# A change to a kernel

A Trainium2 kernel in raw Bass. Each change is traced through the code before it is run; then its result is given, and at the end why.

## The inputs

From the reference program:

~~~python
kernel_name = 'mk_gnn_resnorm_d4_gnn_r32_1d32cd'
~~~

The reference program's inputs, by name, type and shape:

~~~text
x: float32 [3125, 128]
src: int32 [50000]
dst: int32 [50000]
edge_attr_64: float32 [50000, 64]
edge_type_32: int32 [50000]
edge_type_8: int32 [50000]
edge_weight: float32 [50000]
node_type_16: int32 [3125]
L0_gnn_lin_neigh_w: float32 [3, 128, 128]
L0_gnn_lin_root_w: float32 [3, 128, 128]
L0_gnn_lin_root_b: float32 [3, 128]
L0_gnn_ln_w: float32 [3, 128]
L0_gnn_ln_b: float32 [3, 128]
L1_gnn_We1: float32 [64, 128]
L1_gnn_be1: float32 [128]
L1_gnn_We2: float32 [128, 128]
L1_gnn_be2: float32 [128]
L1_gnn_Wt: float32 [1, 128]
L1_gnn_bt: float32 [128]
L1_gnn_Wn1: float32 [256, 128]
L1_gnn_bn1: float32 [128]
L1_gnn_Wn2: float32 [128, 128]
L1_gnn_bn2: float32 [128]
L2_gnn_W1: float32 [8, 128, 128]
L2_gnn_Wl1: float32 [128, 128]
L2_gnn_b1: float32 [128]
L2_gnn_W2: float32 [8, 128, 128]
L2_gnn_Wl2: float32 [128, 128]
L2_gnn_b2: float32 [128]
L3_gnn_Wk: float32 [2, 16, 128, 128]
L3_gnn_Wq: float32 [2, 16, 128, 128]
L3_gnn_Wv: float32 [2, 16, 128, 128]
L3_gnn_Wa: float32 [2, 16, 128, 128]
L3_gnn_Watt: float32 [2, 8, 32, 16, 16]
L3_gnn_Wmsg: float32 [2, 8, 32, 16, 16]
L3_gnn_pri: float32 [2, 8, 32]
L3_gnn_skip: float32 [2, 16]
L3_gnn_ln_g: float32 [2, 128]
L3_gnn_ln_b: float32 [2, 128]
L3_gnn_ff_w: float32 [128, 128]
L3_gnn_ff_b: float32 [128]
~~~

## The kernel

This version passes the check below. Parts that the changes do not touch are left out, as marked.

~~~python
from contextlib import ExitStack
import itertools
import concourse.bass as bass
from concourse import mybir
ALU = mybir.AluOpType
ACT = mybir.ActivationFunctionType
AX = mybir.AxisListType
F32 = mybir.dt.float32
I32 = mybir.dt.int32
ds = bass.ds
P = 128
N = 3125
E = 50000
# ... lines 14 to 20 left out
U = 16
HALF = U // 2
QUADS = U // 4
TILES = 4 * -(-E // (4 * P))
STEPS = -(-(-(-E // P) + NB - 1) // U) * U
TRIPS = STEPS // U
ALL_QUADS = STEPS // 4
SHARE_TILES = 2 * 2 * ALL_QUADS
EDGE_TILES = -(-E // P)
TILE_QUADS = -(-EDGE_TILES // 4)
# ... lines 31 to 56 left out
        self.sem, self.base = sem, 0
    def at(self, count):
        return count + self.base
# ... lines 60 to 72 left out
    return 512 * k, min(NP, 512 * k + 512), range(4 * k, min(NB, 4 * k + 4))
def build(nc, A, out):
    ctx = ExitStack()
    with ctx:
        def sb(name, shape, dt=F32):
            return ctx.enter_context(nc.sbuf_tensor(name, shape, dt))
        def signal(name):
            return Signal(ctx.enter_context(nc.semaphore(name)))
        def dram(name, shape, dt=F32):
            return nc.dram_tensor(name, shape, dt, kind="Internal").ap()
        table = dram("table", [NP, H])
        table8 = dram("table8", [NP * R8, H])
        table32 = dram("table32", [TABLE_NODES * T32, 2 * H])
        edge_part = dram("edge_part", [SHARE_TILES, P, H])
        values = dram("values", [STEPS, P, H])
        col_rows = dram("col_rows", [ALL_QUADS, 4 * P])
        sorted_x = dram("sorted_x", [SORT_TILES * P, H])
        sorted_kvq = dram("sorted_kvq", [SORT_TILES * P, 3 * H])
        sorted_a = dram("sorted_a", [SORT_TILES * P, H])
        ident = sb("ident", [P, P])
        iota_row = sb("iota_row", [P, P])
        zeros = sb("zeros", [P, 512])
        ones = sb("ones", [P, P])
        shift = sb("shift", [P, 2, P])
        head_mask = sb("head_mask", [P, HEADS])
        blk_i = sb("blk_i", [P, STEPS + 4], I32)
        picks = sb("picks", [P, 2 * ALL_QUADS])
        members = sb("members", [P, 4, NB])
        slot_i = sb("slot_i", [P, STEPS + 4], I32)
        need_i = sb("need_i", [P, ALL_QUADS], I32)
        src_s = sb("src_s", [P, STEPS])
        dl_s = sb("dl_s", [P, STEPS])
        t32_s = sb("t32_s", [P, STEPS])
        t8_s = sb("t8_s", [P, STEPS])
        w_s = sb("w_s", [P, STEPS])
        dv_s = sb("dv_s", [P, STEPS])
        node_no = sb("node_no", [P, 1])
        idx_s = sb("idx_s", [P, STEPS], I32)
        rsum = sb("rsum", [P, NB])
        deg = sb("deg", [P, NB])
        Xn = sb("Xn", [P, NB, H])
        Lx = sb("Lx", [P, NB, H])
        work = sb("work", [P, 3 * NP])
        XT, HF = work[:, 0:NP], work[:, 2 * NP:3 * NP]
        Hn = work[:, NP:2 * NP].rearrange("p (b f) -> p b f", f=H)
        deep = work[:, NP:NP + 4 * DEEP * P].rearrange("p (u e) -> p u e", e=P)
        link = sb("link", [P, GSTEPS * P + 1])
        grown = sb("grown", [1, 4, P])
        pos_i = sb("pos_i", [P, NB], I32)
        tile_type = sb("tile_type", [P, SORT_TILES], I32)
        onehot = sb("onehot", [P, U, P])
        red = sb("red", [P, 4, NB])
        wts = sb("wts", [P, 6, H])
        vecs = sb("vecs", [P, 16])
        bc = sb("bc", [P, 2, H])
        brow = sb("brow", [1, H])
        arena = sb("arena", [P, 23936])
        ring = arena[:, 23936 - RING * 2 * H:23936]
        arena_at = nc.sbuf_base - 4 * 23936
        ring_at = arena_at + 4 * (23936 - RING * 2 * H)
        ps = ctx.enter_context(nc.psum_tensor("ps", [P, 8, 512], F32))
        acc, misc = ps[:, 0:7, :], ps[:, 7, :]
        accf = acc.rearrange("p a b -> p (a b)")
        acc_nodes = accf[:, 0:NP].rearrange("p (b f) -> p b f", f=H)
        iota_ps, spare = misc[:, 0:P], accf[:, NP:NP + NB]
        quad_sums = misc[0:ALL_QUADS, :]
        loaded = signal("loaded")
        stored = signal("stored")
        consts = signal("consts")
        vdone = signal("vdone")
        pdone = signal("pdone")
        idx_ready = signal("idx_ready")
        placed = signal("placed")
        weights_in = signal("weights_in")
# ... lines 147 to 152 stand in the diff
        quad_done = signal("quad_done")
        turned = signal("turned")
        evac = signal("evac")
        made = signal("made")
        copied = signal("copied")
        mixed = signal("mixed")
        centred = signal("centred")
        squared = signal("squared")
        varied = signal("varied")
        rooted = signal("rooted")
        scaled = signal("scaled")
        node_in = [signal(f"node_in{b}") for b in range(NB)]
        group_in = [signal(f"group_in{g}") for g in range(SORT_TILES // 4)]
        group_out = [signal(f"group_out{r}") for r in range(6)]
        rows_ready = signal("rows_ready")
        ring_in = [signal(f"ring_in{u}") for u in range(HALF)]
        ring_out = [signal(f"ring_out{u}") for u in range(U)]
        edge_out = [signal(f"edge_out{u}") for u in range(2)]
        row_in = [signal(f"row_in{r}") for r in range(QUADS)]
        cols_turned = signal("cols_turned")
        cols_copied = signal("cols_copied")
        cols_stored = signal("cols_stored")
        summed = signal("summed")
        totals_out = signal("totals_out")
        members_made = signal("members_made")
        produced = signal("produced")
        weighed = signal("weighed")
        paired = signal("paired")
        row_below, row_split = arena[0:CROWS, 0:NB], arena[0:CROWS, 32:32 + NB]
        rows_before = arena[:, 64:64 + NB]
        count_c, thr_c, base_c, dd_c = (arena[0:NB, 100 + r:101 + r] for r in range(4))
        split_below = arena[0:NB, 128:128 + CCOLS]
        count_d, base_d, dd_d = (arena[0:NB, 544 + 32 * r:544 + 32 * r + NB] for r in range(3))
        dd_w = arena[0:NB, 640:640 + P]
        reached = arena[0:NB, 1024:1024 + STEPS]
        split_rows, blk_ps, delta_ps = acc[0:NB, 5, 0:CCOLS], acc[:, 6, 0:STEPS], acc[:, 5, 0:STEPS]
        dst_i = Hn[0:CROWS, 0:4, :].rearrange("p a b -> p (a b)").bitcast(I32)[:, 0:CCOLS]
        dst_f = Hn[0:CROWS, 4:8, :].rearrange("p a b -> p (a b)")[:, 0:CCOLS]
        jrow_i = XT[:, 0:STEPS].bitcast(I32)
        jrow = XT[:, 512:512 + STEPS]
        blk_f = XT[:, 1024:1024 + STEPS]
        tile_f = XT[:, 1536:1536 + STEPS]
        blk128 = XT[:, 2048:2048 + STEPS]
        valid = XT[:, 2560:2560 + STEPS]
        sm = HF[:, 0:12 * 32].rearrange("p (a b) -> p a b", b=32)
        smi = HF[:, 512:512 + 64].bitcast(I32)
        slot_f, turn_f = HF[:, 1024:1024 + STEPS], HF[:, 1536:1536 + STEPS]
        chunk_i = HF[:, 600:604].bitcast(I32)
        chunk_f = HF[:, 604:608]
        start_f, n_f, first_f, last_f, tiles_f, base_f, delta_f, dd_f, thr = (sm[:, r, 0:NB + 1] for r in range(9))
        fields_i = Hn[:, 8:24, :].rearrange("p a b -> p (a b)")[0:TROWS, :].bitcast(I32).rearrange("p (c e k) -> p c e k", c=TCH, k=4)
        fields_f = Lx[:, 0:16, :].rearrange("p a b -> p (a b)")[0:TROWS, :].rearrange("p (c e k) -> p c e k", c=TCH, k=4)
        fields_w = Lx[:, 16:20, :].rearrange("p a b -> p (a b)")[0:TROWS, :].rearrange("p (c e) -> p c e", c=TCH)
        select = arena[0:TROWS, 12000:12000 + TCH * STEPS].rearrange("p (c s) -> p c s", c=TCH)
        dests = [src_s, dl_s, t32_s, t8_s, w_s]
        def col(ap):
            return ap.rearrange("(p a) -> p a", a=1)
        loads = itertools.count()
        def addresses(eng, source, base, first, top):
            regs = [eng.alloc_register(f"at_{next(loads)}") for c in range(source.shape[1])]
            eng.load(regs, source)
            return regs, [eng.snap(r, donate=True, min_val=base + 4 * first, max_val=base + 4 * top, guaranteed_mod_val=0, out_of_modulus=4) - base
                          for r in regs]
        def release(eng, regs):
            for r in regs:
                eng.free_register(r)
        def one_row(ap):
            return ap.rearrange("(a f) -> a f", a=1)
        def over_nodes(ap):
            return ap.partition_broadcast(P)
        lin_b = arena[:, 7680:7680 + 3 * H].rearrange("p (l f) -> p l f", l=L0)
        first_loads = [(wts[:, 0:3, :], A["L0_neigh"].rearrange("l f o -> f l o")),
                       (wts[:, 3:6, :], A["L0_root"].rearrange("l f o -> f l o")),
                       (bc[:, 0, :], over_nodes(A["L0_gnn_ln_w"][L0 - 1])), (bc[:, 1, :], over_nodes(A["L0_gnn_ln_b"][L0 - 1]))]
# ... lines 227 to 229 left out
        with nc.Block() as block:
# ... lines 231 to 290 left out
            def _(dve):
# ... lines 292 to 326 left out
                ch(dve.tensor_tensor(tiles_f[:, 0:NB], tiles_f[:, 0:NB], n_f[:, 0:NB], ALU.mult))
                ch(dve.tensor_tensor_scan(base_f[:, 0:NB], tiles_f[:, 0:NB], zeros[:, 0:NB], 0.0, ALU.add, ALU.add))
                ch(dve.tensor_tensor(base_f[:, 0:NB], base_f[:, 0:NB], tiles_f[:, 0:NB], ALU.subtract))
                ch(dve.tensor_tensor(delta_f[:, 0:NB], first_f[:, 0:NB], base_f[:, 0:NB], ALU.subtract))
                ch(dve.tensor_copy(dd_f[:, 0:1], delta_f[:, 0:1]))
                ch(dve.tensor_tensor(dd_f[:, 1:NB], delta_f[:, 1:NB], delta_f[:, 0:NB - 1], ALU.subtract))
                ch(dve.tensor_tensor(base_d, ident[0:NB, 0:NB], base_f[0:NB, 0:NB], ALU.mult))
                ch(dve.tensor_tensor(dd_d, ident[0:NB, 0:NB], dd_f[0:NB, 0:NB], ALU.mult))
                ch(dve.tensor_reduce(base_c, base_d, AX.X, ALU.add))
                ch(dve.tensor_reduce(dd_c, dd_d, AX.X, ALU.add))
                ch(dve.tensor_scalar(dd_w, ones[0:NB, :], dd_c, None, ALU.mult))
                dve.tensor_scalar(reached, jrow[0:NB, :], base_c, None, ALU.is_ge).then_inc(made.sem, 1)
                dve.wait_ge(turned.sem, 4)
                ch(dve.tensor_scalar(blk_f, blk_ps, 1.0, None, ALU.subtract))
                ch(dve.tensor_tensor(tile_f, jrow, delta_ps, ALU.add))
                ch(dve.tensor_scalar(valid, tile_f, float(TILES) - 0.5, None, ALU.is_lt))
                ch(dve.tensor_scalar(tile_f, tile_f, float(TILES - 1), None, ALU.min))
                for c in range(TCH):
                    inst = dve.tensor_scalar(select[:, c, :], tile_f[0:TROWS, :], chunk_f[0:TROWS, c:c + 1], None, ALU.is_equal)
                inst.then_inc(made.sem, 1)
                ch(dve.tensor_scalar(slot_f, tile_f, float(EDGE_TILES - 1), None, ALU.min))
                ch(dve.tensor_scalar(turn_f, slot_f, float(RING), None, ALU.is_ge))
                for r in range(2, -(-EDGE_TILES // RING)):
                    ch(dve.scalar_tensor_tensor(turn_f, slot_f, float(r * RING), turn_f, ALU.is_ge, ALU.add))
                ch(dve.scalar_tensor_tensor(turn_f, turn_f, -float(RING), slot_f, ALU.mult, ALU.add))
                ch(dve.tensor_scalar(turn_f, turn_f, float(8 * H), float(ring_at), ALU.mult, ALU.add))
                ch(dve.memset(slot_i[:, STEPS:STEPS + 4], ring_at))
                ch(dve.tensor_copy(slot_i[:, 0:STEPS], turn_f))
                ch(dve.tensor_scalar(slot_f, slot_f, 4.0, None, ALU.add))
                ch(dve.tensor_copy(need_i[:, :], slot_f.rearrange("p (n c) -> p n c", c=4)[:, :, 3]))
                ch(dve.tensor_scalar(need_i[:, :], need_i[:, :], 2, None, ALU.arith_shift_right))
                ch(dve.tensor_scalar(blk128, blk_f, float(P), None, ALU.mult))
                ch(dve.memset(blk_i[:, STEPS:STEPS + 4], PSUM_AT))
                ch(dve.tensor_scalar(blk_f, blk128, 4.0, float(PSUM_AT), ALU.mult, ALU.add))
                ch(dve.tensor_copy(blk_i[:, 0:STEPS], blk_f))
                for f, k in ((0, 5), (2, 6), (3, 7), (1, 8), (4, 9)):
                    dve.wait_ge(turned.sem, k)
                    cols = STEPS if f in (1, 4) else TILES
                    ch(dve.tensor_copy(dests[f][:, 0:cols], acc[:, f, 0:cols]))
                ch(dve.tensor_scalar(dv_s[:, :], dl_s[:, :], 1.0, None, ALU.add))
                ch(dve.tensor_tensor(dl_s[:, :], dl_s[:, :], blk128, ALU.subtract))
                ch(dve.scalar_tensor_tensor(valid, dl_s[:, :], 0.0, valid, ALU.is_ge, ALU.mult))
                ch(dve.scalar_tensor_tensor(valid, dl_s[:, :], float(P), valid, ALU.is_lt, ALU.mult))
                ch(dve.tensor_tensor(dv_s[:, :], dv_s[:, :], valid, ALU.mult))
                ch(dve.scalar_tensor_tensor(dl_s[:, :], dl_s[:, :], 1.0, valid, ALU.add, ALU.mult))
                ch(dve.tensor_scalar(dl_s[:, :], dl_s[:, :], 1.0, None, ALU.subtract))
                ch(dve.tensor_copy(idx_s[:, 0:TILES], src_s[:, 0:TILES]))
                ch.close()
        loaded.base, stored.base, consts.base, made.base, turned.base, mixed.base, copied.base = 16, 64, 10, 5, 9, 1, 1
        def onehots(dve, weight, after=None, iota=None, home=onehot):
            depth = home.shape[1] // 4
            if iota is None:
                iota = iota_row[:, :]
            else:
                ch = Chain(dve, vdone)
                ch(dve.tensor_copy(iota, iota_row[:, :]))
                ch.close()
            def body(i, first):
                for q in range(QUADS):
                    n = i * QUADS + q
                    j = i * U + 4 * q
                    at = 4 * (n % depth)
                    if n >= depth:
                        dve.wait_ge(quad_done.sem, quad_done.at(n - depth + 1))
                    if weight is None:
                        is_dst = dve.tensor_tensor(home[:, at:at + 4, :], iota.unsqueeze(1).to_broadcast([P, 4, P]),
                                                   dl_s[:, ds(j, 4)].unsqueeze(2).to_broadcast([P, 4, P]), ALU.is_equal)
                    else:
                        for c in range(4):
                            is_dst = dve.tensor_scalar(home[:, at + c, :], iota, dl_s[:, ds(j + c, 1)], weight[:, ds(j + c, 1)],
                                                       ALU.is_equal, ALU.mult)
                    is_dst.then_inc(onehot_ready.sem, 1)
                    if after is not None:
                        after(i, q, first)
            trips(dve, body)
# ... lines 402 to 408 stand in the diff
            for t in range(EDGE_TILES):
# ... lines 410 to 421 stand in the diff
            regs, places = addresses(pe, blk_i[0:1, j:j + n], PSUM_AT, 0, (NB - 1) * P)
            return regs, [v // 4 for v in places]
        def step_slots(eng, j, n=U, behind=(0,)):
            regs, places = addresses(eng, slot_i[0:1, j:j + n], arena_at, 23936 - RING * 2 * H, 23936 - 2 * H)
            columns = [[(v + 4 * b) // 4 for v in places] for b in behind]
            return (regs, *columns)
        def step_need(eng, n):
            return eng.value_load(need_i[0:1, ds(n, 1)], min_val=1, max_val=TILE_QUADS)
        totals_sb = XT[0:ALL_QUADS, 1024:1536]
        by_quad = XT[0:ALL_QUADS, 0:STEPS].rearrange("p (c n) -> p c n", c=4)
        quad_block = XT[0:ALL_QUADS, 512:516]
        def quad_total(pe, n):
            mm = pe.matmul(quad_sums, picks[:, ALL_QUADS - n:2 * ALL_QUADS - n], deep[:, 4 * (n % DEEP):4 * (n % DEEP) + 4, :].rearrange("p c e -> p (c e)"),
                           start=(n == 0), stop=(n == ALL_QUADS - 1), skip_group_check=True)
            if n == ALL_QUADS - 1:
                mm.then_inc(summed.sem, 1)
        def take_totals(act):
            act.wait_ge(summed.sem, summed.at(1))
            act.activation(totals_sb, quad_sums, ACT.Copy).then_inc(totals_out.sem, 1)
        def add_totals(pe):
            pe.wait_ge(totals_out.sem, totals_out.at(1))
            for c in range(4):
                pe.matmul(spare, totals_sb[:, c * P:(c + 1) * P], members[0:ALL_QUADS, c, :], start=(c == 0), stop=(c == 3), skip_group_check=True)
        def quad_members(dve):
            ch = Chain(dve, vdone)
            ch(dve.tensor_tensor(by_quad, blk_i[0:ALL_QUADS, 0:STEPS].rearrange("p (n c) -> p c n", c=4),
                                 ident[0:ALL_QUADS, 0:ALL_QUADS].unsqueeze(1).to_broadcast([ALL_QUADS, 4, ALL_QUADS]), ALU.mult))
            ch(dve.tensor_reduce(quad_block, by_quad, AX.X, ALU.add))
            ch(dve.tensor_scalar(quad_block, quad_block, -float(PSUM_AT), 1.0 / (4 * P), ALU.add, ALU.mult))
            ch(dve.tensor_tensor(members[0:ALL_QUADS, :, :], iota_row[0:ALL_QUADS, 0:NB].unsqueeze(1).to_broadcast([ALL_QUADS, 4, NB]),
                                 quad_block.unsqueeze(2).to_broadcast([ALL_QUADS, 4, NB]), ALU.is_equal))
            dve.sem_inc(members_made.sem, 1)
            ch.close()
        def totals_over():
            summed.base += 1
            totals_out.base += 1
        def release_steps(dve, n):
            need = step_need(dve, n)
            dve.wait_ge(onehot_ready.sem, onehot_ready.at(n + 1))
            dve.wait_ge(arrived.sem, need + arrived.base)
            dve.sem_inc(step_ready.sem, 1)
        def quad_pass_over():
            onehot_ready.base += ALL_QUADS
            quad_done.base += ALL_QUADS
        def gather_pass_over():
# ... lines 467 to 473 stand in the diff
                if row is None:
                    pe.matmul(accf[:, a:b], ident[:, :], zeros[:, 0:b - a], start=True, stop=False, skip_group_check=True)
                else:
                    pe.matmul(accf[:, a:b].rearrange("p (b f) -> p b f", f=H), ones[0:1, :],
                              row.unsqueeze(1).to_broadcast([1, len(blocks), H]), start=True, stop=False, skip_group_check=True)
        def turn_nodes(pe, source, need):
            for k in range(BANKS):
                need(k)
                for b in span(k)[2]:
                    mm = pe.transpose(accf[:, b * P:(b + 1) * P],
                                      source[:, b, :] if len(source.shape) == 3 else source[:, b * P:(b + 1) * P], ident[:, :])
                mm.then_inc(turned.sem, 1)
        def normalise(ch, dve, src, dst):
            mean, var = red[:, 0, :], red[:, 1, :]
            def over(v):
                return v.unsqueeze(2).to_broadcast([P, NB, H])
            ch(dve.tensor_reduce(mean, src, AX.X, ALU.add))
            ch(dve.tensor_scalar(mean, mean, 1.0 / H, None, ALU.mult))
            dve.tensor_tensor(dst, src, over(mean), ALU.subtract).then_inc(centred.sem, 1)
            dve.wait_ge(squared.sem, squared.at(1))
            ch(dve.tensor_reduce(var, arena[:, 0:NP].rearrange("p (b f) -> p b f", f=H), AX.X, ALU.add))
            dve.tensor_scalar(var, var, 1.0 / H, EPS, ALU.mult, ALU.add).then_inc(varied.sem, 1)
            dve.wait_ge(rooted.sem, rooted.at(1))
            ch(dve.reciprocal(var, var))
            return dve.tensor_tensor(dst, dst, over(var), ALU.mult)
        def normalise_act(act, dst):
            act.wait_ge(centred.sem, centred.at(1))
            act.activation(arena[:, 0:NP], dst.rearrange("p b f -> p (b f)"), ACT.Square).then_inc(squared.sem, 1)
            act.wait_ge(varied.sem, varied.at(1))
            act.activation(red[:, 1, :], red[:, 1, :], ACT.Sqrt).then_inc(rooted.sem, 1)
        def normalised():
            for s in (centred, squared, varied, rooted):
                s.base += 1
        def residual_norm_phase(prepare=None):
            with nc.Block() as block:
                @block.scalar
                def _(act):
                    normalise_act(act, Xn[:, :, :])
                @block.vector
                def _(dve):
                    ch = Chain(dve, vdone)
                    if prepare is not None:
                        prepare(ch, dve)
                    ch(normalise(ch, dve, Xn[:, :, :], Xn[:, :, :]))
                    ch.close()
            normalised()
        def load_phase_part(sp, loads):
            for dst_ap, src_ap in loads:
                sp.dma_start(dst_ap, src_ap).then_inc(loaded.sem, 16)
        def table_phase(src, scale=1.0, bias=0.0, loads=(), w=None, row=None, index=None):
            with nc.Block() as block:
                @block.sync
                def _(sp):
                    load_phase_part(sp, loads)
                    if w is not None:
                        sp.wait_ge(copied.sem, copied.at(BANKS))
                        sp.dma_start(table.rearrange("(b p) f -> p b f", p=P),
                                     HF[:, :].rearrange("p (b f) -> p b f", f=H)).then_inc(stored.sem, 16)
                        sp.wait_ge(stored.sem, stored.at(16))
                @block.tensor
                def _(pe):
                    turn_nodes(pe, src[:, :, :], lambda k: None)
                    if w is not None:
                        pe.wait_ge(loaded.sem, loaded.at(16 * len(loads)))
                        for k in range(BANKS):
                            a, b, blocks = span(k)
                            pe.wait_ge(evac.sem, evac.at(k + 1))
                            if row is not None:
                                pe.matmul(accf[:, a:b].rearrange("p (b f) -> p b f", f=H), ones[0:1, :],
                                          row.unsqueeze(1).to_broadcast([1, len(blocks), H]), start=True, stop=False, skip_group_check=True)
                            for b in blocks:
                                mm = pe.matmul(accf[:, b * P:(b + 1) * P], XT[:, b * P:(b + 1) * P], w,
                                               start=(row is None), stop=True, skip_group_check=True)
                            mm.then_inc(made.sem, 1)
# ... lines 548 to 555 left out
                def _(dve):
                    ch = Chain(dve, vdone)
                    if index is not None:
                        ch(dve.scalar_tensor_tensor(w1_f, src_s[:, 0:TILES], float(index[1]), index[0][:, 0:TILES], ALU.mult, ALU.add))
                        ch(dve.tensor_copy(idx_s[:, 0:TILES], w1_f))
# ... lines 561 to 574 left out
        def aggregate_phase(tab, weight, root=None, row=None, sums=None, edges=None, ahead=None):
            with nc.Block() as block:
                @block.gpsimd
                def _(pool):
# ... lines 579 to 582 left out
                    gathers(pool, tab, H, freed, rest=2 if edges else 4)
# ... lines 584 to 597 left out
                def _(pe):
# ... lines 599 to 610 left out
                    def body(i, first):
                        if edges is None:
                            block_regs, blocks = step_blocks(pe, i * U)
                            slot_regs, slots = step_slots(pe, i * U)
                        elif first:
                            held[0] = fetch(0)
                        for u in range(U):
# ... lines 618 to 630 left out
                            o = deep[:, (i * U + u) % (4 * DEEP), :]
# ... lines 632 to 863 left out
        def act_squares(act, k, src, done, home=None):
            act.wait_ge(centred.sem, centred.at(done))
# ... lines 866 to 990 left out
        if STAGE >= 2:
# ... lines 992 to 994 left out
            with nc.Block() as block:
                @block.gpsimd
                def _(pool):
# ... lines 998 to 1001 left out
                    gathers(pool, table, H, freed, joins, rest=4)
# ... lines 1003 to 1043 left out
                def _(pe):
# ... lines 1045 to 1049 left out
                    def body(i, first):
                        block_regs, blocks = step_blocks(pe, i * U)
                        for u in range(U):
# ... lines 1053 to 1057 left out
                            o, b = deep[:, (i * U + u) % (4 * DEEP), :], blocks[u]
                            mm = pe.matmul(accf[:, ds(b, P)], relu_h[:, (i * U + u) % (4 * RELUS), :], o,
# ... lines 1060 to 1204 left out
        if STAGE >= 3:
# ... lines 1206 to 1259 left out
            with nc.Block() as block:
# ... lines 1261 to 1298 left out
                def _(dve):
# ... lines 1300 to 1305 left out
                    ch(dve.tensor_copy(idx_s[:, 0:TILES], w1_f))
# ... lines 1307 to 1365 left out
        if STAGE >= 4:
# ... lines 1367 to 1396 left out
            vals = arena[:, 7600:7600 + U * H].rearrange("p (r f) -> p r f", r=U)
            msgs = arena[:, 9648:9648 + U * H].rearrange("p (r f) -> p r f", r=U)
# ... lines 1399 to 1409 left out
            def place_rows(pool, src, b):
                pool.indirect_dma_start(sorted_x, bass.IndirectOffsetOnAxis(ap=pos_i[:, b:b + 1], axis=0),
# ... lines 1412 to 1422 left out
            def by_type_phase(src, weights, sorted_y, layer=None, heard=False):
# ... lines 1424 to 1428 left out
                with nc.Block() as block:
# ... lines 1430 to 1452 left out
                    def _(pe):
                        regs = [pe.alloc_register(f"at_{next(loads)}") for n in range(SORT_TILES)]
                        for t in range(0, SORT_TILES, U):
                            part = regs[t:t + U]
# ... lines 1457 to 1526 left out
            def key_value_table_phase(columns):
                turned_cols = onehot[0:ALL_QUADS, 0:4, :].rearrange("p c e -> p (c e)")
                units = [(b, half, kv) for b in range(NB) for half in range(2) for kv in range(2)]
                with nc.Block() as block:
                    @block.gpsimd
                    def _(pool):
                        for b in range(NB):
                            pool.indirect_dma_start(kvq(b), None, sorted_kvq,
                                                    bass.IndirectOffsetOnAxis(ap=pos_i[:, b:b + 1], axis=0)).then_inc(node_in[b].sem, 16)
# ... lines 1536 to 1614 left out
            def score_phase():
# ... lines 1616 to 1618 left out
                with nc.Block() as block:
                    @block.gpsimd
                    def _(pool):
# ... lines 1622 to 1626 left out
                            stored_quads[0] = n
                        gathers(pool, table32, 2 * H, freed, rest=4)
                    @block.sync
                    def _(sp):
                        def body(i, first):
                            for q in range(QUADS):
                                n = i * QUADS + q
                                if not first:
                                    sp.wait_ge(ring_out[q].sem, ring_out[q].at(64 * i))
                                slot_regs, slots = step_slots(sp, n * 4, 4, behind=(H,))
                                for s in slots:
                                    sp.lower_ap(arena[:, ds(s, H)])
                                sp.wait_ge(arrived.sem, step_need(sp, n) + arrived.base)
                                for c in range(4):
                                    sp.dma_start(values[ds(n * 4 + c, 1), :, :].rearrange("a e f -> (a e) f"),
                                                 arena[:, ds(slots[c], H)]).then_inc(ring_out[q].sem, 16)
                                release(sp, slot_regs)
                        trips(sp, body)
                        for q in range(QUADS):
                            sp.wait_ge(ring_out[q].sem, ring_out[q].at(64 * TRIPS))
                    @block.scalar
                    def _(act):
                        for n in range(ALL_QUADS):
                            if n >= QUADS:
                                act.wait_ge(onehot_ready.sem, onehot_ready.at(n - QUADS + 1))
                            act.dma_start(cols_ring[:, n % QUADS, :], col_rows[n, :].partition_broadcast(P)).then_inc(row_in[n % QUADS].sem, 16)
                    @block.vector
                    def _(dve):
                        def across(n):
                            dve.wait_ge(row_in[n % QUADS].sem, row_in[n % QUADS].at(16 * (n // QUADS + 1)))
                            if n >= DEEP:
                                dve.wait_ge(made.sem, made.at(n - DEEP + 1))
                            dve.tensor_scalar(across_ring[:, n % DEEP, :], cols_ring[:, n % QUADS, :], node_no[:, 0:1], None,
                                              ALU.is_equal).then_inc(onehot_ready.sem, 1)
                        def multiply(n):
                            slot_regs, slots = step_slots(dve, n * 4, 4)
                            dve.wait_ge(arrived.sem, step_need(dve, n) + arrived.base)
                            dve.wait_ge(made.sem, made.at(n + 1))
                            if n >= 2:
                                dve.wait_ge(copied.sem, copied.at(n - 1))
                            for c in range(4):
                                product = dve.tensor_tensor(prod[:, n % 2, c, :], arena[:, ds(slots[c], H)], ps[:, n % 8, c * P:(c + 1) * P], ALU.mult)
                            product.then_inc(mixed.sem, 1)
                            release(dve, slot_regs)
                        def reduce(n):
                            dve.wait_ge(mixed.sem, mixed.at(n + 1))
                            dve.tensor_reduce(score[:, 4 * n:4 * n + 4, :].rearrange("p s h -> p (s h)"),
                                              prod[:, n % 2, :, :].rearrange("p s (h o) -> p (s h) o", o=HS), AX.X, ALU.add).then_inc(copied.sem, 1)
                        for n in range(AHEAD):
                            across(n)
                        for n in range(ALL_QUADS):
                            if n + AHEAD < ALL_QUADS:
                                across(n + AHEAD)
                            multiply(n)
                            if n > 0:
                                reduce(n - 1)
                        reduce(ALL_QUADS - 1)
                    @block.tensor
                    def _(pe):
                        Qn_flat = Qn.rearrange("p b f -> p (b f)")
                        for n in range(ALL_QUADS):
                            if n % QUADS == 0:
                                block_regs, blocks = step_blocks(pe, n * 4)
                                for b in blocks:
                                    pe.lower_ap(Qn_flat[:, ds(b, P)])
                            pe.wait_ge(onehot_ready.sem, onehot_ready.at(n + 1))
                            if n >= 8:
                                pe.wait_ge(mixed.sem, mixed.at(n - 7))
                            for c, b in enumerate(blocks[n % QUADS * 4:n % QUADS * 4 + 4]):
                                mm = pe.matmul(ps[:, n % 8, c * P:(c + 1) * P], across_ring[:, n % DEEP, c * P:(c + 1) * P],
                                               Qn_flat[:, ds(b, P)], start=True, stop=True)
                            mm.then_inc(made.sem, 1)
                            if n % QUADS == QUADS - 1:
                                release(pe, block_regs)
# ... lines 1701 to 1707 stand in the diff
                    s.base += ALL_QUADS
                for s in ring_out[0:QUADS]:
                    s.base += 64 * TRIPS
            def softmax_phase():
                wide = arena[:, 14256:14256 + STEPS * HEADS].rearrange("p (g x) -> p g x", g=GSTEPS)
                with nc.Block() as block:
                    @block.vector
                    def _(dve):
                        ch = Chain(dve, vdone)
                        for g0, g1 in ((0, 12), (12, GSTEPS)):
                            dve.tensor_tensor(wide.rearrange("p g (c h) -> p g c h", h=HEADS)[:, g0:g1, :, :],
                                              score.rearrange("p (c g) h -> p g c h", g=GSTEPS)[:, g0:g1, :, :],
                                              keep[:, :].rearrange("p (c g) -> p g c", g=GSTEPS)[:, g0:g1, :].unsqueeze(3).to_broadcast([P, g1 - g0, CHUNKS, HEADS]),
                                              ALU.min).then_inc(mixed.sem, 1)
                        dve.wait_ge(turned.sem, turned.at(7))
                        turned_scores = accf[:, 0:LINKS]
                        rev = slice(None, None, -1)
                        out_f = rows[:, 4, :].rearrange("p (c h) -> p h c", h=HEADS)
                        out_b = rows[:, 5, :].rearrange("p (c h) -> p h c", h=HEADS)
                        in_f = rows[:, 2, :].rearrange("p (h c) -> p h c", h=HEADS)
                        in_b = rows[:, 3, :].rearrange("p (h c) -> p h c", h=HEADS)
                        def scan_f(links, first, op, data=scan_in):
                            return dve.tensor_tensor_scan(ahead, links[:, 0:LINKS], data, first, ALU.min, op)
                        def scan_b(links, first, op, data=scan_in):
                            return dve.tensor_tensor_scan(behind[:, rev], links[:, 1:LINKS + 1][:, rev], data[:, rev], first, ALU.min, op)
                        def carries(whole, none, op):
                            ch(dve.tensor_copy(rows[:, 0, :].rearrange("p (h c) -> p h c", h=HEADS), misc[0:1, P:2 * P].rearrange("p (c h) -> p h c", h=HEADS)))
                            ch(dve.tensor_copy(rows[:, 1, :].rearrange("p (h c) -> p h c", h=HEADS),
                                               misc[0:1, 2 * P:3 * P].rearrange("p (c h) -> p h c", h=HEADS)[:, :, rev]))
                            for r in range(2):
                                ch(dve.tensor_tensor_scan(rows[:, 2 + r, :], whole[:, r, :], rows[:, r, :], none, ALU.min, op))
                                ch(dve.memset(rows[:, 4 + r, :], none))
                            ch(dve.tensor_copy(out_f[:, :, 1:CHUNKS], in_f[:, :, 0:CHUNKS - 1]))
                            dve.tensor_copy(out_b[:, :, rev][:, :, 1:CHUNKS], in_b[:, :, 0:CHUNKS - 1]).then_inc(copied.sem, 1)
                        ch(scan_f(link, -BIG, ALU.max, turned_scores))
                        scan_b(link, -BIG, ALU.max, turned_scores).then_inc(copied.sem, 1)
                        ch(dve.tensor_scalar(join, link[:, :], TINY, None, ALU.max))
                        ch(dve.tensor_scalar(joined, grow, TINY, None, ALU.max))
                        dve.wait_ge(turned.sem, turned.at(8))
                        carries(grow, -BIG, ALU.max)
                        dve.wait_ge(turned.sem, turned.at(9))
                        ch(dve.tensor_copy(carry, misc[:, 0:2]))
                        ch(scan_f(link, open_f, ALU.max, turned_scores))
                        ch(scan_b(link, open_b, ALU.max, turned_scores))
                        ch(dve.tensor_tensor(ahead, ahead, behind, ALU.max))
                        for c0, c1 in cuts:
                            dve.tensor_tensor(scan_in[:, c0:c1], accf[:, c0:c1], ahead[:, c0:c1], ALU.subtract).then_inc(copied.sem, 1)
                        dve.wait_ge(evac.sem, evac.at(2))
                        ch(scan_f(join, TINY, ALU.add, raised))
                        scan_b(join, TINY, ALU.add, raised).then_inc(copied.sem, 1)
                        dve.wait_ge(turned.sem, turned.at(10))
                        carries(joined, TINY, ALU.add)
                        dve.wait_ge(turned.sem, turned.at(11))
                        ch(dve.tensor_copy(carry, misc[:, 0:2]))
                        ch(scan_f(join, open_f, ALU.add, raised))
                        ch(dve.tensor_tensor(behind[:, LINKS - 1:LINKS], join[:, LINKS:LINKS + 1], open_b, ALU.min))
                        ch(dve.tensor_tensor_scan(behind[:, 0:LINKS - 1][:, rev], raised[:, 1:LINKS][:, rev], join[:, 1:LINKS][:, rev],
                                                  behind[:, LINKS - 1:LINKS], ALU.add, ALU.min))
                        for c0, c1 in cuts:
                            dve.tensor_tensor(ahead[:, c0:c1], ahead[:, c0:c1], behind[:, c0:c1], ALU.add).then_inc(copied.sem, 1)
                        for n, (c0, c1) in enumerate(cuts):
                            dve.wait_ge(evac.sem, evac.at(3 + n))
                            dve.tensor_tensor(scan_in[:, c0:c1], scan_in[:, c0:c1], ahead[:, c0:c1], ALU.subtract).then_inc(copied.sem, 1)
                        for k in range(7):
                            g0, g1 = 4 * k, min(GSTEPS, 4 * k + 4)
                            dve.wait_ge(turned.sem, turned.at(12 + k))
                            dve.tensor_copy(score.rearrange("p (c g) h -> p g c h", g=GSTEPS)[:, g0:g1, :, :],
                                            accf[:, g0 * P:g1 * P].rearrange("p (g c h) -> p g c h", c=CHUNKS, h=HEADS))
                        ch.close()
                    @block.scalar
                    def _(act):
                        for n, (c0, c1) in enumerate(cuts):
                            act.wait_ge(copied.sem, copied.at(3 + n))
                            act.activation(raised[:, c0:c1], scan_in[:, c0:c1], ACT.Exp).then_inc(evac.sem, 1)
# ... lines 1782 to 1802 left out
            def message_phase():
                with nc.Block() as block:
                    @block.sync
                    def _(sp):
                        def body(i, first):
                            for q in range(QUADS):
                                if not first:
                                    sp.wait_ge(mixed.sem, mixed.at(i * QUADS + q - 3))
                                sp.dma_start(vals[:, 4 * q:4 * q + 4, :],
                                             values[ds(i * U + 4 * q, 4), :, :].rearrange("a e f -> e a f")).then_inc(ring_in[q].sem, 16)
                        trips(sp, body)
                    @block.scalar
                    def _(act):
                        def body(i, first):
                            for q in (1, 3):
# ... lines 1818 to 1820 left out
                                for c in range(4):
                                    act.activation(apart[:, q // 2, c, :], iota_row[:, :], ACT.Square, scale=-1.0,
                                                   bias=dl_s[:, ds(i * U + 4 * q + c, 1)]).then_inc(squared.sem, 1)
# ... lines 1824 to 1827 left out
                    def _(dve):
                        def body(i, first):
                            for q in range(QUADS):
                                n = i * QUADS + q
                                j = i * U + 4 * q
# ... lines 1833 to 1844 left out
                    def _(pe):
                        fill_rows(pe, None)
                        def body(i, first):
                            block_regs, blocks = step_blocks(pe, i * U)
# ... lines 1849 to 1868 left out
            for l in range(2):
                kvq_weights = [[A["L3_gnn_Wk"][n], A["L3_gnn_Wv"][n], A["L3_gnn_Wq"][n]] for n in range(2)]
                if l == 0:
                    with nc.Block() as block:
# ... lines 1873 to 1892 left out
                        def _(dve):
# ... lines 1894 to 1903 left out
                            ch(dve.tensor_copy(idx_s[:, 0:TILES], w1_f))
# ... lines 1905 to 1915 left out
                with nc.Block() as block:
# ... lines 1917 to 1920 left out
                    def _(pool):
                        for b in range(NB):
                            pool.indirect_dma_start(hf_nodes[:, b, :], None, sorted_a,
                                                    bass.IndirectOffsetOnAxis(ap=pos_i[:, b:b + 1], axis=0)).then_inc(node_in[b].sem, 16)
# ... lines 1925 to 2045 left out
def kernel(**inputs):
# ... lines 2047 to 2050 left out
    ints = np.stack([a["src"], a["dst"], a["edge_type_32"], a["edge_type_8"]], axis=1)
# ... lines 2052 to 2085 left out
~~~

## The check

Each version is built for the chip and then run in the instruction-level simulator with its race detector on. The run must end, and the outputs must be finite and agree with the reference within bounds. A version can fail by a data race, a semaphore race, a deadlock, NaN or inf, wrong values, a read of memory that it has not written, or a refusal by the build. The simulator fills memory that was never written with NaN and refuses most reads of bytes that still belong to an earlier tile.

## Change 1, to the kernel above

~~~diff
--- before.py
+++ after.py
@@ -147,6 +147,7 @@
         fetched = signal("fetched")
         go = signal("go")
         gathered = [signal(f"gathered{u}") for u in range(U)]
+        fourth = [signal(f"fourth{u}") for u in range(U)]
         arrived = signal("arrived")
         onehot_ready = signal("onehot_ready")
         step_ready = signal("step_ready")
@@ -402,7 +403,9 @@
         def gathers(pool, tab, width, freed, joins=None, rest=4):
             handed = [0]
             def hand_over(k):
-                pool.wait_ge(gathered[k % U].sem, gathered[k % U].at(64 * (k // U) + 16 * min(4, EDGE_TILES - 4 * k)))
+                pool.wait_ge(gathered[k % U].sem, gathered[k % U].at(48 * (k // U) + 16 * min(3, EDGE_TILES - 4 * k)))
+                if 4 * k + 3 < EDGE_TILES:
+                    pool.wait_ge(fourth[k % U].sem, fourth[k % U].at(16 * (k // U) + 16))
                 if joins is not None:
                     joins(pool, k)
                 pool.sem_inc(arrived.sem, 1)
@@ -410,12 +413,14 @@
                 if t % 4 == 0 and t >= RING:
                     freed(pool, (t - RING + 3 + NB - 1) // 4)
                 pool.indirect_dma_start(ring[:, ds(t % RING * 2 * H, width)], None, tab,
-                                        bass.IndirectOffsetOnAxis(ap=idx_s[:, t:t + 1], axis=0)).then_inc(gathered[t // 4 % U].sem, 16)
+                                        bass.IndirectOffsetOnAxis(ap=idx_s[:, t:t + 1], axis=0)).then_inc((fourth if t % 4 == 3 else gathered)[t // 4 % U].sem, 16)
                 if t % 4 == 3:
-                    done = t // 4 + 1
-                    for k in range(handed[0], done if done % rest == 0 else done - 1):
-                        hand_over(k)
-                        handed[0] = k + 1
+                    k = t // 4
+                    if k > 0:
+                        hand_over(k - 1)
+                        handed[0] = k
+                    if (k + 1) % rest == 0:
+                        pool.wait_ge(gathered[k % U].sem, gathered[k % U].at(48 * (k // U) + 48))
             for k in range(handed[0], TILE_QUADS):
                 hand_over(k)
         def step_blocks(pe, j, n=U):
@@ -467,7 +472,8 @@
             quad_pass_over()
             arrived.base += TILE_QUADS
             for k in range(TILE_QUADS):
-                gathered[k % U].base += 16 * min(4, EDGE_TILES - 4 * k)
+                gathered[k % U].base += 16 * min(3, EDGE_TILES - 4 * k)
+                fourth[k % U].base += 16 * (4 * k + 3 < EDGE_TILES)
         def fill_rows(pe, row):
             for k in range(BANKS):
                 a, b, blocks = span(k)
@@ -1701,7 +1707,8 @@
                 onehot_ready.base += ALL_QUADS
                 arrived.base += TILE_QUADS
                 for q in range(TILE_QUADS):
-                    gathered[q % U].base += 16 * min(4, EDGE_TILES - 4 * q)
+                    gathered[q % U].base += 16 * min(3, EDGE_TILES - 4 * q)
+                    fourth[q % U].base += 16 * (4 * q + 3 < EDGE_TILES)
                 for s in row_in:
                     s.base += 16 * TRIPS
                 for s in (mixed, made, copied):
~~~

### Trace

1. The diff, hunk by hunk.
 - Hunk 1: 16 new semaphores, `fourth[0..15]`.
 - Hunk 2: `hand_over(k)` waits on `gathered[k % U]` at 48 per earlier turn plus up to 48, and on `fourth[k % U]` when the quad has a fourth tile.
 - Hunk 3: the DMA of each `t % 4 == 3` signals `fourth`. The quad handed over is always `k - 1`. At a rest point Pool waits only on three DMAs of quad k.
 - Hunk 4: `gather_pass_over` moves `gathered` by up to 48 and `fourth` by 16 or 0 per quad.
 - Hunk 5: the same at the end of `score_phase`.
 - No buffer, bank, shape or access pattern changes.

2. Constants. E = 50000 gives EDGE_TILES = 391 and TILE_QUADS = 98. N = 3125 in blocks of 128 gives NB = 25 (`node_in` and `members` use it). STEPS = ceil(415/16)*16 = 416, TRIPS = 26 and ALL_QUADS = 104. Quad 97 holds tiles 388, 389 and 390 only. RING stands in a left-out line.

3. Do the increments and waits agree in the first trips? Tiles 0, 1, 2 add 48 to `gathered[0]`, and tile 3 adds 16 to `fourth[0]`. At t = 3, k = 0: `if k > 0` is false and (0+1)%4 is not 0, so nothing happens. At t = 7, k = 1: `hand_over(0)` waits for `gathered[0]` ≥ 48 and `fourth[0]` ≥ 16, both exact totals, then raises `arrived` to 1. `handed[0]` becomes 1. At t = 15, k = 3: `hand_over(2)`, then the rest wait asks `gathered[3]` ≥ 48. Three DMAs have been issued on it, so it can be met.

4. A middle trip across semaphore reuse: k = 16, t = 64..67. `gathered[0]` goes from 48 to 96 and `fourth[0]` from 16 to 32. At t = 71, `hand_over(16)` waits for 48*1+48 = 96 and 16*1+16 = 32. Could an increment of another quad meet these? Quad 0 was fully waited for at t = 7, long before quad 16 was issued, and quad 32 comes long after. Each threshold equals everything issued on that semaphore so far, so only full completion meets it. The Trainium skill's DMA page says why this matters for a semaphore shared by DMAs in flight: an intermediate value does not tell which bytes have landed.

5. The last trip. At t = 387, k = 96: `hand_over(95)`, `handed[0]` = 96, and 97 is no multiple of 4 or 2. Tiles 388..390 go to `gathered[97 % 16 = 1]`, and none has t % 4 == 3. The closing loop hands over 96 and 97. Quad 97 waits for 48*6 + 16*min(3, 3) = 336. Slot 1 carries k = 1, 17, 33, 49, 65, 81, 97, seven quads of 48 = 336. The guard `4 * k + 3 < EDGE_TILES` gives 391 < 391, false, so no wait is made on an increment that never comes.

6. Bases. Slot 1 of `gathered` moves by 7*48 = 336 and slot 1 of `fourth` by 6*16 = 96, with 0 for k = 97; both match the issues. Slot 0 has k = 0..96 in seven quads, 336 and 112; k = 96 gives 387 < 391, true. `score_phase` has the same sums. Stage 2's base move, and any other use of `gathered`, are in left-out lines. `gather_pass_over` is the shared helper, but whether stage 2 calls it cannot be read.

7. Can a consumer read a tile before it lands? Readers wait on `arrived` with need = (min(tile, 390) + 4) >> 2, so tile 3 needs 1 and tile 390 needs 98. `arrived` is raised only after both waits in `hand_over`, so the `fourth` tile is covered too. The rest point no longer proves tile 4k+3 landed, but it also no longer raises `arrived` for k. That order holds without assuming anything about DMA completion order.

8. Can the later hand-over deadlock with `freed`? Before, at t = 4K, `arrived` was K at rest points and K-1 elsewhere; now it is K-1 everywhere. `freed` asks for step quad number (4K - RING + 27)//4, counted from 0. For RING divisible by 4 that is K - RING/4 + 6. Step quad n-1 ends at step 4n-1, whose tile is at most 4n-1 since each block change can only repeat a tile, so n step quads need at most n arrived tile quads. The wait is met if K - RING/4 + 7 ≤ K - 1, that is RING ≥ 32.
 The margin does not depend on K, and the earlier code ran with `arrived` = K-1 at K % 4 of 1, 2 and 3. For example, with RING = 32, K = 8 asks for 7 step quads with 7 tile quads arrived. For the smallest RING the arithmetic still holds at 32; the value itself and the body of `freed` are unseen.

9. In `score_phase` the ring readers are the SP stores and the VectorE `multiply`. Multiply n waits for `arrived` by `step_need(n)`, then for `made` and `copied`, neither of which asks for later tiles. `across(n + AHEAD)` waits on `row_in` and `made.at(n + AHEAD - DEEP + 1)`, not on gathers. SP waits on `ring_out`, which it increments with its own earlier stores. No link back to an undelivered quad is seen.

10. Ring overwrite: tile t writes slot t % RING after `freed`, and Pool has itself waited for tile t - RING in an earlier `hand_over`, at least for RING ≥ 8. Thus neither write-after-write nor write-after-read opens up. `idx_s` is rewritten only after every gather was waited for, by the closing loop.

11. Outstanding SWDGE work: when quad k is issued, `hand_over(k-2)` has already passed, so at most two quads, eight DMAs, are in flight. That was already the peak at non-rest points. At a rest point one DMA instead of none may remain, and then four more follow. The skill names descriptor overflow of the Pool carveout as a hazard, but the peak does not rise.

12. `joins(pool, k)` now runs for rest quads after quad k+1 is issued, as it did for the other quads. Its body is left out; its order against `arrived` and k is unchanged.

13. Semaphore space. Printed signals: 10 + 16 + 14 + 25 + SORT_TILES/4 + 6 + 1 + 8 + 16 + 2 + 4 + 9 = 111 plus SORT_TILES/4. Adding 16 gives 127 plus perhaps a dozen. The skill gives 256 per NeuronCore; even with some reserved this leaves room. `fourth` is created through `signal`, so `.sem`, `.base` and `.at` exist, and the conditional expression picks a list before indexing, which is legal.

14. Weighing. Counts, thresholds and bases agree at first, middle and last trips, including the three-tile quad. The riskiest new access is a reader of the fourth tile of a rest quad. It is closed by `pool.wait_ge(fourth[k % U].sem, ...at(16 * (k // U) + 16))` before `pool.sem_inc(arrived.sem, 1)`. The residual risk is a deadlock through the later hand-over, or a base in unseen lines. The forecast is a pass.

Verdict before the run: it passes the check (chance of passing: 88 in 100).

### Result

The version passed the check. It also gave the right result on a Trainium2 chip.

## Why change 1 passed

A near version failed with a semaphore race:

~~~text
SemaphoreRace: Pool (I-542) waits for semaphore $113 gathered3 >= 48, which can be met by Pool (I-528) (incremented it to 16), Pool (I-531) (incremented it to 32), Pool (I-534) (incremented it to 48) and also by Pool (I-531) (incremented it to 32), Pool (I-534) (incremented it to 48), Pool (I-537) (incremented it to 64): on hardware the wait may pass after either.
~~~

From that version to this one:

~~~diff
--- before.py
+++ after.py
@@ -148,4 +148,5 @@
         go = signal("go")
         gathered = [signal(f"gathered{u}") for u in range(U)]
+        fourth = [signal(f"fourth{u}") for u in range(U)]
         arrived = signal("arrived")
         onehot_ready = signal("onehot_ready")
@@ -403,5 +404,7 @@
             handed = [0]
             def hand_over(k):
-                pool.wait_ge(gathered[k % U].sem, gathered[k % U].at(64 * (k // U) + 16 * min(4, EDGE_TILES - 4 * k)))
+                pool.wait_ge(gathered[k % U].sem, gathered[k % U].at(48 * (k // U) + 16 * min(3, EDGE_TILES - 4 * k)))
+                if 4 * k + 3 < EDGE_TILES:
+                    pool.wait_ge(fourth[k % U].sem, fourth[k % U].at(16 * (k // U) + 16))
                 if joins is not None:
                     joins(pool, k)
@@ -411,5 +414,5 @@
                     freed(pool, (t - RING + 3 + NB - 1) // 4)
                 pool.indirect_dma_start(ring[:, ds(t % RING * 2 * H, width)], None, tab,
-                                        bass.IndirectOffsetOnAxis(ap=idx_s[:, t:t + 1], axis=0)).then_inc(gathered[t // 4 % U].sem, 16)
+                                        bass.IndirectOffsetOnAxis(ap=idx_s[:, t:t + 1], axis=0)).then_inc((fourth if t % 4 == 3 else gathered)[t // 4 % U].sem, 16)
                 if t % 4 == 3:
                     k = t // 4
@@ -418,5 +421,5 @@
                         handed[0] = k
                     if (k + 1) % rest == 0:
-                        pool.wait_ge(gathered[k % U].sem, gathered[k % U].at(64 * (k // U) + 48))
+                        pool.wait_ge(gathered[k % U].sem, gathered[k % U].at(48 * (k // U) + 48))
             for k in range(handed[0], TILE_QUADS):
                 hand_over(k)
@@ -470,5 +473,6 @@
             arrived.base += TILE_QUADS
             for k in range(TILE_QUADS):
-                gathered[k % U].base += 16 * min(4, EDGE_TILES - 4 * k)
+                gathered[k % U].base += 16 * min(3, EDGE_TILES - 4 * k)
+                fourth[k % U].base += 16 * (4 * k + 3 < EDGE_TILES)
         def fill_rows(pe, row):
             for k in range(BANKS):
@@ -1704,5 +1708,6 @@
                 arrived.base += TILE_QUADS
                 for q in range(TILE_QUADS):
-                    gathered[q % U].base += 16 * min(4, EDGE_TILES - 4 * q)
+                    gathered[q % U].base += 16 * min(3, EDGE_TILES - 4 * q)
+                    fourth[q % U].base += 16 * (4 * q + 3 < EDGE_TILES)
                 for s in row_in:
                     s.base += 16 * TRIPS
~~~

The riskiest place is the rest wait issued right after tile 4k+3. It asks for part of quad k's gathers, and DMAs in flight together on one semaphore can fill each other's part of the count. The near version put all four gathers of quad 3 on `gathered3` and waited for 48. The message names two sets that reach it: I-528, I-531, I-534, or I-531, I-534, I-537.

Here `(fourth if t % 4 == 3 else gathered)` moves the fourth increment off that semaphore. The wait `at(48 * (k // U) + 48)` then equals everything issued on `gathered[k % U]`, so only all three completions meet it. The tile left out is covered by `pool.wait_ge(fourth[k % U].sem, ...)` before `pool.sem_inc(arrived.sem, 1)`. The bases advance by the same 48 and 16, and quad 97, with three tiles, adds nothing to `fourth`.

The deciding rule is that a wait must not be reachable by different sets of increments. It comes from the message. The Trainium skill's DMA page agrees that an intermediate count does not tell which bytes landed. In the near version `hand_over` still asked for the full 64 before `arrived`, so its ambiguous wait likely harmed no data; the chip was not run on it.

The trace in hindsight. The forecast was right. Step 4 decided it: "Each threshold equals everything issued on that semaphore so far"; step 3 shows it for the rest wait. Step 8 is false where it says "the earlier code ran with `arrived` = K-1 at K % 4 of 1, 2 and 3": that holds for `rest=4`, but with `rest=2`, used when `edges` is set, K % 4 = 2 had `arrived` = K. Its K - RING/4 + 6 and RING ≥ 32 recount correctly. Steps 8 and 10 rested on the unseen RING or `freed`; steps 6, 12 and 13 on other left-out lines. The result settles the doubts about deadlock, bases and semaphore space.

To carry over. When a wait is added for some of several DMAs in flight, check that its threshold is the full sum issued so far on that semaphore, or that each increment left out is ordered after the counted ones; if DMAs are split over two semaphores, recount waits and bases for the short last group.
